# A change to a kernel

A Trainium2 kernel in raw Bass. Each change is traced through the code before it is run; then its result is given, and at the end why.

## The inputs

From the reference program:

~~~python
kernel_name = 'mk_adaln_d2_jaxref_r4_621a87'
~~~

The reference program's inputs, by name, type and shape:

~~~text
L0_attn_x: float32 [4, 1024, 256]
L0_attn_W_in: float32 [256, 1024]
L0_attn_conv_w: float32 [512, 4]
L0_attn_conv_b: float32 [512]
L0_attn_W_x: float32 [512, 33]
L0_attn_dt_w: float32 [512]
L0_attn_dt_b: float32 [512]
L0_attn_A_log: float32 [512, 16]
L0_attn_D: float32 [512]
L0_attn_W_out: float32 [512, 256]
L0_ffn_Wr: float32 [256, 8]
L0_ffn_W1: float32 [8, 256, 384]
L0_ffn_W2: float32 [8, 384, 256]
L0_ffn_W3: float32 [8, 256, 384]
L0_c: float32 [4, 256]
L0_wmod: float32 [256, 1536]
L1_attn_Wqkv: float32 [3072, 256]
L1_attn_Wo: float32 [256, 1024]
L1_ffn_gate_w: float32 [16, 256]
L1_ffn_w1: float32 [16, 256, 512]
L1_ffn_w2: float32 [16, 512, 256]
L1_c: float32 [4, 256]
L1_wmod: float32 [256, 1536]
~~~

## The kernel

This version passes the check below. Parts that the changes do not touch are left out, as marked.

~~~python
from contextlib import ExitStack
import numpy as np
import concourse.bass as bass
from concourse import mybir
ALU = mybir.AluOpType
ACT = mybir.ActivationFunctionType
F32 = mybir.dt.float32
U32, I32 = mybir.dt.uint32, mybir.dt.int32
AX_X = mybir.AxisListType.X
P = 128
B, T, E = 4, 1024, 256
TILES = B * T // P
# ... lines 13 to 15 left out
DI, NS, DC = 512, 16, 4
MD = DI // P
CH = 512
CPB = T // CH
CT = CH // P
G = 2
NG = NS // G
STEPS = NS * MD
# ... lines 24 to 53 left out
def link_on(eng, sem):
    count = [0]
    def link(ins):
        count[0] += 1
        ins.then_inc(sem, 1)
        eng.wait_ge(sem, count[0])
    return link
def finish_stats(nc, dve, link, sh, std_ready, rstd_wait):
# ... lines 62 to 68 left out
    nc.vector.scalar_tensor_tensor(out=sh.var[:], in0=sh.var[:], scalar=1.0 / E, in1=sh.dif[:],
                                   op0=ALU.mult, op1=ALU.add).then_inc(std_ready, 1)
# ... lines 71 to 93 left out
def phase_mamba(nc, d, sh):
    with ExitStack() as ctx:
        sb = lambda name, shape: ctx.enter_context(nc.sbuf_tensor(name, shape, F32))
        ps = lambda name, shape: ctx.enter_context(nc.psum_tensor(name, shape, F32))
        sem = ctx.enter_context(Semaphores(nc, "ss_"))
        CHUNKS, HALVES, GH = B * CPB, MD // 2, NS // 2
        HS, GS = 2 * NS, 4
        GC = HALVES * GH
        OWN = (1, 5)
        PE_GROUPS = (0, 2, 3, 1, 4, 6, 5, 7)
        OTHER = tuple(g for g in range(GH) if g not in OWN)
        NO, NV = len(OWN), len(OTHER)
        RING_DA, RING_DBX, RING_H, RING_B, RING_C = 4, 3, 6, 2, 3
        x_main = sb("x_main", [P, 2, DC - 1 + CH])
        tail = sb("tail", [P, MD, DC - 1])
        x_conv = sb("x_conv", [P, 2, MD, CH])
        gate = sb("gate", [P, MD + 2, CH])
# ... lines 111 to 117 stand in the diff
        own_h = sb("own_h", [P, 2, 2, CH])
        hc = sb("hc", [P, RING_H, CH])
        state = sb("state", [P, STEPS])
        d_diag = sb("d_diag", [P, MD, P])
        xn = sb("xn", [P, CT, E])
        c_t, c_act = sb("c_t", [P, 2, KE, B]), sb("c_act", [P, 2, KE, B])
        mod_t, mod_a, mod_s = sb("mod_t", [P, 2, KE, 6, B]), sb("mod_a", [P, KE, 2, B]), sb("mod_s", [P, KE, 2, B])
        taps = sh.mods[:, 0:2].rearrange("p k b e -> p (k b e)").rearrange("p (m j q) -> p m j q", m=MD, j=DC)
        a_log, off = sb("a_log", [P, MD, NS]), sb("off", [P, TILES])
        y_ps = [ps(f"y_ps{i}", [P, CH]) for i in range(2)]
        da_ps = [ps(f"da_ps{i}", [P, CH]) for i in range(RING_DA)]
        proj_ps = [ps(f"proj_ps{i}", [P, CH]) for i in range(2)]
        wmod = (hc[:].rearrange("p r t -> p (r t)").rearrange("p (k f) -> p k f", k=KE),
                dbx[:, 1:].rearrange("p r n m t -> p (r n m t)")[:, 0:KE * 6 * E].rearrange("p (k f) -> p k f", k=KE))
# ... lines 132 to 148 stand in the diff
        x_in = [sem(f"x_in{i}") for i in range(6)]
        wmod_in, small_in, main_in, z_in = [sem("wmod_in0"), sem("wmod_in1")], sem("small_in"), sem("main_in"), sem("z_in")
        block = ctx.enter_context(nc.Block())
        half_of = lambda s: s // HS
        group_of = lambda s: s % HS // GS
        is_own = lambda s: group_of(s) in OWN
        m_of = lambda s: half_of(s) * 2 + s % 2
        gate_of = lambda c, hf: gate[:, 0:2] if hf == 0 else gate[:, 2 + c % 2 * 2:4 + c % 2 * 2]
        states_of = lambda a: a.rearrange("p (o t) -> p o t", o=1)
        def scans_to(c, s):
            return c * STEPS + s + 1
        def groups_to(c, hf, g):
            return c * GC + hf * GH + g + 1
        def hc_at(c, s):
            return ((c * HALVES + half_of(s)) * NV + OTHER.index(group_of(s))) * GS + s % GS
        def own_to(c, hf, g):
            return (c * HALVES + hf) * NO + OWN.index(g) + 1
        norm_part = lambda tile: next(n for n, (a, b) in enumerate(NORM_PARTS) if tile < b)
        zeros_over = lambda tiles, wide: sh.zeros[:, 0:wide].rearrange("p (o e) -> p o e", o=1).broadcast_to([P, tiles, wide])
        @block.sync
# ... lines 169 to 175 stand in the diff
                    sp.wait_ge(S["dbx_ready"], at - RING_B + 1)
                if hf == 0 and g == 0:
                    sp.wait_ge(S["bc_stored"], c * 16 + 16)
                sp.dma_start(b_all[:, at % RING_B], d["bc_rows"][c, 2 * g:2 * g + 2].partition_broadcast(P)).then_inc(b_loaded[at % RING_B], 16)
            def load_c(c, hf, g):
                at = groups_to(c, hf, g) - 1
                if at >= RING_C:
                    back = at - RING_C
                    bc, bh, bg = back // GC, back // GH % HALVES, back % GH
                    if bg in OWN:
                        sp.wait_ge(S["own_ready"], own_to(bc, bh, bg))
                    else:
                        sp.wait_ge(S["hc_ready"], hc_at(bc, bh * HS + bg * GS + GS - 1) + 1)
                if hf == 0 and g == 0:
                    sp.wait_ge(S["bc_stored"], c * 16 + 16)
                sp.dma_start(c_all[:, at % RING_C], d["bc_rows"][c, NS + 2 * g:NS + 2 * g + 2].partition_broadcast(P)).then_inc(c_loaded[at % RING_C], 16)
            def fill(c, g):
                first_row = c * (FILL1 * P) + g * 2 * P
                part = d["slots1"][first_row:first_row + 2 * P, :].rearrange("(a p) e -> p a e", p=P)
                sp.dma_start(part, zeros_over(2, ROW)).then_inc(S["filled"], 16)
            def fill_more(c, g):
                first_row = (c * CT + g * 2) * P
                part = d["more0"][first_row:first_row + 2 * P, :].rearrange("(a p) e -> p a e", p=P)
                sp.dma_start(part, zeros_over(2, E)).then_inc(S["filled"], 16)
            def store_x(c):
                sp.wait_ge(S["out_added"], (c + 1) * 2)
                rows = d["sums0"][c * CH:(c + 1) * CH, :].rearrange("(j p) e -> p j e", p=P)
                sp.dma_start(rows, sh.x[:, c * CT:(c + 1) * CT]).then_inc(sh.x_stored, 16)
            def load_w(b):
                sp.wait_ge(S["out_done"], b * CPB * 2)
# ... lines 206 to 210 left out
            for dst, src in (
                (sh.conv_w[:], d["L0_attn_conv_w"].rearrange("(m p) j -> p m j", p=P)),
                (sh.vecs[:], d["vecs"]),
                (sh.w_x[:], d["L0_attn_W_x"].rearrange("(k p) f -> p k f", p=P)),
# ... lines 215 to 230 left out
            sp.dma_start(sh.mods[:, 2], d["mod_rows"][0, 2].partition_broadcast(P)).then_inc(S["g_in"], 16)
            sp.wait_ge(S["zeros_set"], 1)
            for rows in (d["slots1"][FILL1 * P * CHUNKS:], d["out"][B * T:], d["sums0"][B * T:], d["more0"][B * T:]):
                sp.dma_start(rows.rearrange("(a p) e -> p a e", p=P), zeros_over(rows.shape[0] // P, rows.shape[1])).then_inc(S["filled"], 16)
            for c in range(CHUNKS):
                for i in range(GC):
# ... lines 237 to 242 left out
                    elif c + 1 < CHUNKS:
# ... lines 244 to 254 left out
            sp.wait_ge(S["filled"], 16 * ((FILL1 // 2 + CT // 2) * CHUNKS + 4))
            store_x(CHUNKS - 1)
        @block.tensor
        def _(pe):
            def mod_product(l):
                pe.wait_ge(wmod_in[l], 16)
                for j in range(6):
                    for k in range(KE):
                        for kk in range(KE):
                            mm = nc.tensor.matmul(mod_ps[l][:, k, j, :], wmod[l][:, kk, j * E + k * P:j * E + (k + 1) * P], c_act[:, l, kk, :],
                                                  start=(kk == 0), stop=(kk == KE - 1))
                mm.then_inc(S["mod_done"], 1)
            def turn_mod():
                pe.wait_ge(S["mod_ready"], 2)
                for l in range(2):
                    for k in range(KE):
                        mm = nc.tensor.transpose(rows_ps[:, l, k * P:(k + 1) * P], mod_t[:, l, k].rearrange("p j b -> p (j b)"), sh.ident[:])
                mm.then_inc(S["turned_mod"], 1)
            def bank_free(c, use):
# ... lines 274 to 276 left out
                elif use in ("main0", "main1"):
                    if c == 0:
                        pe.wait_ge(S["h_set"], int(use[4]) + 1)
                    else:
                        pe.wait_ge(S["z_copied"], (c - 1) * MD + int(use[4]) + 3)
                elif use in ("main2", "main3", "bc", "delta"):
# ... lines 283 to 285 left out
                    elif c == 1 or user < 2:
                        pe.wait_ge(S["conv_done"], (c - 1) * MD + user + 1)
                    else:
                        pe.wait_ge(S["out_added"], (c - 2) * 2 + user - 1)
                elif use in ("back0", "back1"):
                    par = int(use[4])
                    if c + 1 < CHUNKS:
                        pe.wait_ge(S["raw_taken" if par else "bc_copied"], c + 2 + par)
                    else:
                        pe.wait_ge(S["out_added"], (c - 1) * 2 + par + 1)
                elif use in ("back2", "back3"):
                    if c + 2 < CHUNKS:
                        pe.wait_ge(S["conv_done"], (c + 1) * MD + int(use[4]) + 1)
                    elif c + 1 < CHUNKS:
# ... lines 300 to 302 left out
                elif use in ("z0", "z1"):
# ... lines 304 to 306 left out
                    else:
                        pe.wait_ge(S["raw_taken" if par else "bc_copied"], 1 + par)
                elif use in ("z2", "z3"):
                    if c + 1 < CHUNKS:
                        pe.wait_ge(S["h_set"], (c + 1) * KE + int(use[1]) - 1)
                    else:
                        pe.wait_ge(S["z_copied"], c * MD + int(use[1]) - 1)
                elif use in ("out0", "out1"):
                    pe.wait_ge(S["y_copied"], c * MD + int(use[3]) + 3)
            def turn(c, j):
# ... lines 317 to 320 left out
                pe.wait_ge(S["xn_ready"], n + 1)
                for k in range(KE):
                    mm = nc.tensor.transpose(proj_ps[k][:, j * P:(j + 1) * P], xn[:, n % CT, k * P:(k + 1) * P], sh.ident[:])
                mm.then_inc(S["xn_turned"], 1)
            def project(c, m):
                bank_free(c, f"main{m}" if m < MD else f"z{m - MD}")
                if m == 0:
                    pe.wait_ge(S["h_set"], (c + 1) * KE)
                    if c == 0:
                        pe.wait_ge(main_in, 16)
                if m == MD and c == 0:
                    pe.wait_ge(z_in, 16)
                for k in range(KE):
                    mm = nc.tensor.matmul(proj_ps[m % 2][:], sh.w_in[:, k, m * P:(m + 1) * P], h_in[:, c % 2, k, :],
                                          start=(k == 0), stop=(k == KE - 1))
                mm.then_inc(S["main_done" if m < MD else "z_done"], 1)
# ... lines 337 to 345 stand in the diff
                pe.wait_ge(S["y_taken"], c * MD + m + 1)
                bank = proj_ps[m % 2]
                for j in range(CT):
                    mm = nc.tensor.transpose(bank[:, j * P:(j + 1) * P], u[:, c % 2, m, j * P:(j + 1) * P], sh.ident[:])
                mm.then_inc(S["y_turned"], 1)
            def bc_product(c):
                bank_free(c, "bc")
                for k in range(MD):
                    if c == 0:
# ... lines 355 to 375 stand in the diff
                first, last = k % HS < 2, k % HS >= HS - 2
                halves = c * HALVES + hf
                if first and halves:
                    pe.wait_ge(S["y_taken"], (halves - 1) * 2 + par + 1)
                if first:
                    for j in range(CT):
                        at = slice(j * P, (j + 1) * P)
                        nc.tensor.matmul(y_ps[par][:, at], x_conv[:, c % 2, hf * 2 + par, at], d_diag[:, hf * 2 + par, :], start=(j == 0), stop=False)
                if g in OWN:
                    if i == 0:
                        pe.wait_ge(S["own_ready"], own_to(c, hf, g))
# ... lines 387 to 391 left out
                for j in range(CT):
                    at = slice(j * P, (j + 1) * P)
                    mm = nc.tensor.matmul(y_ps[par][:, at], source[:, at], sh.ident[:], start=False, stop=(last and j == CT - 1), is_transpose=True)
                mm.then_inc(done, 1)
            def out_product(c, pair):
# ... lines 397 to 399 left out
                for i in range(2):
                    j = pair * 2 + i
                    for k in range(MD):
                        nc.tensor.matmul(proj_ps[pair][:, i * E:(i + 1) * E], u[:, c % 2, k, j * P:(j + 1) * P], sh.w_out[:, k, :],
                                         start=(k == 0), stop=False)
                    mm = nc.tensor.matmul(proj_ps[pair][:, i * E:(i + 1) * E], sh.ident[:], sh.x[:, c * CT + j, :], start=False, stop=True)
                mm.then_inc(S["out_done"], 1)
# ... lines 407 to 422 left out
            for c in range(CHUNKS):
                for k in range(STEPS):
                    sum_states(c, k)
                    if k in PE_Z:
                        project(c, MD + 2 + PE_Z.index(k))
                    if c + 1 < CHUNKS:
                        if k in PE_MAIN:
                            project(c + 1, PE_MAIN.index(k))
                        if k in PE_CONV:
                            convolve(c + 1, PE_CONV.index(k))
                    if c and k in PE_BACK[0:2]:
                        turn_back(c - 1, PE_BACK.index(k) + 2)
                    if c and k in PE_OUT:
                        out_product(c - 1, PE_OUT.index(k))
                    if c + 1 < CHUNKS:
                        if k == PE_BC:
                            bc_product(c + 1)
                        if k == PE_DELTA:
                            delta_product(c + 1)
                    if k in PE_BACK[2:4]:
                        turn_back(c, PE_BACK.index(k) - 2)
                    if c + 1 < CHUNKS:
                        if k in PE_NEXT:
                            project(c + 1, MD + PE_NEXT.index(k))
                    if c + 2 < CHUNKS and k in PE_TURN:
                        turn(c + 2, PE_TURN.index(k))
# ... lines 449 to 453 left out
        def _(act):
            def deviation(n):
                at = slice(*NORM_PARTS[n])
                act.wait_ge(S["var_ready"], n + 1)
                nc.scalar.activation(sh.var[:, at], sh.var[:, at], ACT.Sqrt).then_inc(S["std_ready"], 1)
            def norm(c, j):
                n = c * CT + j
                act.wait_ge(S["norm_ready"], norm_part(n) + 1)
                if n >= CT:
                    act.wait_ge(S["xn_turned"], n - CT + 1)
                nc.scalar.activation(xn[:, n % CT, :], sh.x[:, n, :], ACT.Identity, bias=off[:, n:n + 1],
                                     scale=sh.rstd[:, n:n + 1]).then_inc(S["xn_ready"], 1)
            def take_turned(c, k):
                act.wait_ge(S["xn_turned"], (c + 1) * CT)
                if c == 0:
                    act.wait_ge(S["mod_ready"], 1)
                elif c >= 2:
                    act.wait_ge(S["z_done"], (c - 1) * MD)
                b = c // CPB
                nc.scalar.activation(h_in[:, c % 2, k, :], proj_ps[k][:], ACT.Identity, bias=mod_t[:, 0, k, 0, b:b + 1],
                                     scale=mod_t[:, 0, k, 1, b:b + 1]).then_inc(S["h_set"], 1)
            def take_main(c, m):
                at = c * MD + m
                act.wait_ge(S["main_done"], at + 1)
                if c == 0 and m >= 2:
                    act.wait_ge(S["first_conv"], m - 1)
                elif c == 1 and m < 2:
                    act.wait_ge(S["first_conv"], m + 3)
                elif c:
                    act.wait_ge(S["conv_summed"], at - MD - 1)
                head = sh.zeros[:, 0:DC - 1] if c % CPB == 0 else tail[:, m, :]
                nc.scalar.copy(x_main[:, m % 2, 0:DC - 1], head)
# ... lines 486 to 500 stand in the diff
            def silu_conv(c):
                if c == 0:
                    for m in range(MD):
                        act.wait_ge(S["first_conv"], m + 1)
                        nc.scalar.activation(x_conv[:, 0, m, :], x_conv[:, 0, m, :], ACT.Silu).then_inc(S["conv_act"], 1)
                else:
                    act.wait_ge(S["conv_done"], c * MD)
                    nc.scalar.activation(x_conv[:, c % 2], x_conv[:, c % 2], ACT.Silu).then_inc(S["conv_act"], 1)
            def take_z(c, m):
                act.wait_ge(S["z_done"], c * MD + m + 1)
                if m < 2 and c >= 1:
                    act.wait_ge(S["y_gated"], (c - 1) * HALVES + 1)
                elif m >= 2 and c >= 2:
                    act.wait_ge(S["y_gated"], (c - 1) * HALVES)
                nc.scalar.copy(gate_of(c, m // 2)[:, m % 2, :], proj_ps[m % 2][:]).then_inc(S["z_copied"], 1)
            def silu_z(c):
                act.wait_ge(S["z_copied"], (c + 1) * MD)
                both = gate[:].rearrange("p (h m) t -> p h m t", m=2)[:, 0:2 + c % 2:1 + c % 2]
                nc.scalar.activation(both, both, ACT.Silu).then_inc(S["z_act"], 1)
            def copy_bc(c):
# ... lines 521 to 527 stand in the diff
                for dst, fun in ((delta, ACT.Relu), (u, ACT.Abs)):
                    ins = nc.scalar.activation(dst[:, c % 2, m, :], proj_ps[1][:], fun, bias=sh.vecs[:, 2, m:m + 1],
                                               scale=sh.vecs[:, 1, m:m + 1])
                if m == MD - 1 or (c == 0 and m == 1):
                    ins.then_inc(S["raw_taken"], 1)
            def softplus(c, part, count):
                act.wait_ge(S["raw_taken"], count)
                nc.scalar.activation(part, part, ACT.Exp, scale=-1.0).then_inc(S["soft_chain"], 1)
                act.wait_ge(S["soft_chain"], count)
                nc.scalar.activation(part, part, ACT.Ln, bias=1.0).then_inc(S["soft_ready"], 1)
            def decay(c, s):
                m, n = m_of(s), s % HS // 2
                if c == 0 and s % HS == 0:
                    act.wait_ge(S["delta_ready"], half_of(s) + 1)
                elif s == 0:
# ... lines 543 to 550 left out
                if at >= 0:
# ... lines 552 to 554 left out
                    else:
                        act.wait_ge(S["hc_ready"], hc_at(bc, bs) + 1)
                        if bc % CPB == 0:
                            nc.scalar.copy(state[:, bs:bs + 1], da_ps[s % RING_DA][:, CH - 1:CH]).then_inc(S["states_kept"], 1)
                            act.wait_ge(S["states_kept"], hc_at(bc // CPB, bs) + 1)
                nc.scalar.activation(da_ps[s % RING_DA][:], delta[:, c % 2, m, :], ACT.Exp,
                                     scale=sh.a_neg[:, m, n:n + 1]).then_inc(S["da_ready"], 1)
            def keep_own(c, hf, g):
                first = hf * HS + g * GS
                act.wait_ge(S["scanned"], scans_to(c, first + GS - 1))
                nc.scalar.copy(state[:, first:first + GS], own_h[:].rearrange("p n m t -> p (n m) t")[:, :, CH - 1]).then_inc(S["own_kept"], 1)
            def take_y(c, m):
# ... lines 567 to 570 left out
                nc.scalar.copy(u[:, c % 2, m, :], y_ps[par][:]).then_inc(S["y_taken"], 1)
            def take_out(c, pair):
                tile = c * CT + 2 * pair
                act.wait_ge(S["out_done"], c * 2 + pair + 1)
                nc.scalar.copy(sh.x[:, tile:tile + 2, :], proj_ps[pair][:].rearrange("p (i e) -> p i e", i=2)).then_inc(S["out_added"], 1)
# ... lines 576 to 605 left out
            for c in range(CHUNKS):
                for s in range(STEPS):
                    decay(c, s)
                    for par in range(2):
                        if s == ACT_Y + par and c:
                            take_y(c - 1, 2 + par)
                        if s == HS + ACT_Y + par:
                            take_y(c, par)
                    if c % CPB == 0 and s % HS - ACT_KEEP in tuple(g * GS for g in OWN):
                        keep_own(c, half_of(s), (s % HS - ACT_KEEP) // GS)
                    if s in ACT_Z:
                        take_z(c, 2 + ACT_Z.index(s))
                    if s == ACT_SILU:
# ... lines 619 to 624 left out
                    if s in ACT_BACK[2:4]:
                        take_back(c, ACT_BACK.index(s) - 2)
                    if c + 1 < CHUNKS:
                        if s in ACT_MAIN:
                            take_main(c + 1, ACT_MAIN.index(s))
                        if s in ACT_CONV:
                            take_conv(c + 1, ACT_CONV.index(s))
                    if c and s in ACT_BACK[0:2]:
                        take_back(c - 1, ACT_BACK.index(s) + 2)
                    if c and s in ACT_OUT:
                        take_out(c - 1, ACT_OUT.index(s))
                    if c + 1 < CHUNKS:
                        if s == ACT_BC:
                            copy_bc(c + 1)
                        if s in ACT_RAW:
                            take_raw(c + 1, ACT_RAW.index(s))
                        if s == ACT_SOFT:
                            softplus(c + 1, u[:, (c + 1) % 2], c + 3)
                        if s in ACT_NEXT:
                            take_z(c + 1, ACT_NEXT.index(s))
                    if c + 2 < CHUNKS:
                        if s in ACT_XN:
                            norm(c + 2, ACT_XN.index(s))
                        if s in ACT_TURN:
                            take_turned(c + 2, ACT_TURN.index(s))
# ... lines 650 to 656 left out
        def _(pool):
            def product(c, hf, g):
# ... lines 659 to 661 left out
                elif hf == 0 and g == 0:
# ... lines 663 to 668 left out
                pair = u[:, c % 2, 2 * hf:2 * hf + 2, :].rearrange("p (o m) t -> p o m t", o=1).broadcast_to([P, 2, 2, CH])
                rows = b_all[:, at % RING_B].rearrange("p n (o t) -> p n o t", o=1).broadcast_to([P, 2, 2, CH])
                nc.gpsimd.tensor_tensor(dbx[:, at % RING_DBX], pair, rows, ALU.mult).then_inc(S["dbx_ready"], 1)
            def own_output(c, hf, g):
# ... lines 673 to 677 left out
                rows = c_all[:, at % RING_C].rearrange("p n (o t) -> p n o t", o=1).broadcast_to([P, 2, 2, CH])
# ... lines 679 to 682 left out
            def scale_out(b):
                pool.wait_ge(S["w_loaded"], b * 16 + 16)
                if b == 0:
                    pool.wait_ge(S["g_in"], 16)
                g_a = sh.mods[:, 2, b, :].rearrange("p (o e) -> p o e", o=1).broadcast_to([P, MD, E])
                nc.gpsimd.tensor_tensor(sh.w_out[:], sh.w_out[:], g_a, ALU.mult).then_inc(S["w_ready"], 1)
            def multiply_u(c):
                pool.wait_ge(S["delta_ready"], c + 2)
                nc.gpsimd.tensor_tensor(u[:, c % 2], delta[:, c % 2], x_conv[:, c % 2], ALU.mult).then_inc(S["u_ready"], 1)
            def gate_y(c, hf):
                pool.wait_ge(S["y_copied"], (c * HALVES + hf + 1) * 2)
                if hf == 0:
                    pool.wait_ge(S["z_act"], c + 1)
                pair = u[:, c % 2, 2 * hf:2 * hf + 2, :]
                nc.gpsimd.tensor_tensor(pair, pair, gate_of(c, hf), ALU.mult).then_inc(S["y_gated"], 1)
            nc.gpsimd.memset(sh.ident[:], 0.0).then_inc(S["ident_set"], 1)
            pool.wait_ge(S["ident_set"], 1)
# ... lines 700 to 709 stand in the diff
                    hf, g = i // GH, i % GH
                    product(c, hf, g)
                    if c % CPB == 1 and i == POOL_W:
                        scale_out(c // CPB)
                    if g - POOL_OWN in OWN:
                        own_output(c, hf, g - POOL_OWN)
                    if c and i == POOL_GATE[0]:
                        gate_y(c - 1, 1)
                    if i == POOL_GATE[1]:
                        gate_y(c, 0)
                    if c + 1 < CHUNKS and i == POOL_DELTA:
                        finish_delta(c + 1)
                    if c + 1 < CHUNKS and i == POOL_U:
# ... lines 723 to 725 left out
        def _(dve):
            def convolve(m, j):
                xm, w, bank = x_main[:, m % 2, j:j + CH], sh.conv_w[:, m, j:j + 1], proj_ps[m % 2][:]
                if j == 0:
                    dve.wait_ge(S["main_copied"], m + 1)
                else:
                    dve.wait_ge(S["conv_chain"], m * (DC - 2) + j)
                out = x_conv[:, 0, m, :] if j == DC - 2 else bank
                ins = nc.vector.scalar_tensor_tensor(out=out, in0=xm, scalar=w, in1=bank, op0=ALU.mult, op1=ALU.add)
                ins.then_inc(S["conv_chain"] if j < DC - 2 else S["first_conv"], 1)
            def first_delta(hf):
# ... lines 737 to 740 left out
                nc.vector.tensor_tensor(u[:, 0, pair], delta[:, 0, pair], x_conv[:, 0, pair], ALU.mult).then_inc(S["u_ready"], 1)
            link_norm, link_mod = link_on(dve, S["norm_chain"]), link_on(dve, S["mod_chain"])
            def variance(n):
# ... lines 744 to 750 left out
                nc.vector.scalar_tensor_tensor(out=var, in0=var, scalar=1.0 / E, in1=dif, op0=ALU.mult, op1=ALU.add).then_inc(S["var_ready"], 1)
            def finish_norm(n):
                at = slice(*NORM_PARTS[n])
                mean, var, rstd = sh.mean[:, at], sh.var[:, at], sh.rstd[:, at]
                dve.wait_ge(S["std_ready"], n + 1)
                link_norm(nc.vector.reciprocal(rstd, var))
                nc.vector.scalar_tensor_tensor(out=off[:, at], in0=mean, scalar=-0.5, in1=rstd, op0=ALU.mult, op1=ALU.mult).then_inc(S["norm_ready"], 1)
            def part_stats(a, b):
                for i in range(a, b):
                    ins = nc.vector.bn_stats(sh.stats[:, i, :], sh.x[:, i, :])
                link_norm(ins)
# ... lines 762 to 776 left out
            def scan(c, s):
# ... lines 778 to 789 left out
                if is_own(s):
# ... lines 791 to 793 left out
                    elif before >= 0:
# ... lines 795 to 802 left out
                    dve.wait_ge(S["summed"], v + 1 - RING_H)
                if s % GS == 0:
                    dve.wait_ge(c_loaded[at % RING_C], 16 * (at // RING_C + 1))
                nc.vector.tensor_tensor(hc[:, v % RING_H, :], da_ps[s % RING_DA][:], c_all[:, at % RING_C, s % GS // 2, :],
                                        ALU.mult).then_inc(S["hc_ready"], 1)
            def out_stats(c, pair):
                dve.wait_ge(S["out_added"], c * 2 + pair + 1)
                for i in range(2):
                    tile = c * CT + 2 * pair + i
                    nc.vector.bn_stats(sh.stats[:, tile, :], sh.x[:, tile, :])
            dve.wait_ge(x_in[0], 16)
            part_stats(0, CT)
# ... lines 815 to 823 stand in the diff
                nc.vector.tensor_scalar(d_diag[:, m, :], sh.ident[:], sh.vecs[:, 3, m:m + 1], None, ALU.mult).then_inc(S["diag_set"], 1)
            for m in range(MD):
                for j in range(DC - 1):
                    convolve(m, j)
            dve.wait_ge(x_in[1], 16)
            part_stats(CT, TPB)
            variance(1)
            dve.wait_ge(S["a_exp"], 1)
            nc.vector.tensor_scalar(sh.a_neg[:], a_log[:], -1.0, None, ALU.mult).then_inc(S["a_set"], 1)
            for hf in range(HALVES):
                first_delta(hf)
            finish_norm(1)
# ... lines 836 to 841 left out
            for c in range(CHUNKS):
                for s in range(STEPS):
# ... lines 844 to 846 left out
                    if c == 0 and s == DVE_RSTD:
                        finish_norm(2)
                    if c:
                        for pair, at in enumerate(DVE_OUT):
# ... lines 851 to 855 left out
def phase_route(nc, d, sh):
    NE = EXPERTS0
    RT = 4
    with ExitStack() as ctx:
        sb = lambda name, shape, dt=F32: ctx.enter_context(nc.sbuf_tensor(f"rt_{name}", shape, dt))
        ps = lambda name, shape: ctx.enter_context(nc.psum_tensor(f"rt_{name}", shape, F32))
# ... lines 862 to 885 left out
        before = sb("before", [P, NE, TILES])
# ... lines 887 to 899 left out
        (mods_in, gate_in, var_ready, std_ready, chain, half_ready, row_ready, row_turned, turn_copied, logits_done,
         logits_copied, consts_ready, score_ready, masks_ready, ranked, gap_ready, exp_ready, meta_ready, meta_stored, lane_hot, block_hot, block_set, held_done,
         pool_chain) = (
            sem(n) for n in ("mods_in gate_in var_ready std_ready chain half_ready row_ready row_turned turn_copied logits_done "
                             "logits_copied consts_ready score_ready masks_ready ranked gap_ready exp_ready "
                             "meta_ready meta_stored lane_hot block_hot block_set held_done pool_chain").split())
# ... lines 906 to 908 left out
        def _(sp):
            load_mods(sp, d, sh, 0, 1, mods_in)
            sp.dma_start(gate_w[:], d["L0_ffn_Wr"].rearrange("(k p) n -> p k n", p=P)).then_inc(gate_in, 16)
            with sp.Fori(0, B) as b:
                for th in range(CPB):
                    sp.wait_ge(row_ready, b * TPB + (th + 1) * CT + 4)
                    rows = d["rows0"][bass.ds(b * T + th * CH, CH), 0:E].rearrange("(j p) e -> p j e", p=P)
# ... lines 916 to 927 left out
        def _(pool):
# ... lines 929 to 944 left out
            of_token = lambda b: token[:, b * TPB:(b + 1) * TPB].rearrange("p (k t o) -> p k t o", k=1, o=1).broadcast_to([P, 2, TPB, TILES0])
# ... lines 946 to 949 left out
        def _(act):
            act.wait_ge(var_ready, 1)
            nc.scalar.activation(sh.var[:], sh.var[:], ACT.Sqrt).then_inc(std_ready, 1)
            with act.Fori(0, B) as b:
                for j in range(TPB):
                    act.wait_ge(row_turned, b * TPB + j + 1 + TPB)
                    act.wait_ge(logits_done, b * TPB + j + 1)
                    nc.scalar.copy(h_tr[:, j % RT], turned[j % RT][:]).then_inc(turn_copied, 1)
                act.wait_ge(logits_done, b * TPB + TPB + RT)
                nc.scalar.copy(logits[:, bass.ds(b * TPB, TPB), :], logit_ps[:]).then_inc(logits_copied, 1)
# ... lines 960 to 1006 left out
        def _(dve):
            link = link_on(dve, chain)
            finish_stats(nc, dve, link, sh, var_ready, std_ready)
# ... lines 1010 to 1015 left out
            over = lambda a: a.rearrange("p (t o) -> p t o", o=1).broadcast_to([P, TILES, NE])
# ... lines 1017 to 1054 left out
            link(nc.vector.tensor_tensor(cand[:], rank[:], offs[:].rearrange("p (o e) -> p o e", o=1).broadcast_to([P, TILES, NE]), ALU.add))
# ... lines 1056 to 1062 left out
            wide = lambda a, b, n: a[:, :, b * TPB:(b + 1) * TPB].rearrange("p k (t o) -> p k t o", o=1).broadcast_to([P, 2, TPB, n])
            every = lambda a, n: a[:].rearrange("p (k t o) -> p k t o", k=1, t=1).broadcast_to([P, 2, TPB, n])
# ... lines 1065 to 1077 left out
def phase_experts0(nc, d, sh):
    U = 4
    with ExitStack() as ctx:
        sb = lambda name, shape: ctx.enter_context(nc.sbuf_tensor(f"e0_{name}", shape, F32))
        ps = lambda name, shape: ctx.enter_context(nc.psum_tensor(f"e0_{name}", shape, F32))
# ... lines 1083 to 1096 left out
        x_turned, x_copied, h_done, silu_done, prod_done, p_turned, p_copied, y_done, y_copied, steps_set, weight_chain, gate_chain = (
            sem(n) for n in "x_turned x_copied h_done silu_done prod_done p_turned p_copied y_done y_copied steps_set weight_chain gate_chain".split())
# ... lines 1099 to 1189 left out
        def _(act):
            def copy_x(j, r):
# ... lines 1192 to 1194 left out
                nc.scalar.copy(xt[:, r % 2], x_ps[:]).then_inc(x_copied, 1)
# ... lines 1196 to 1257 left out
def phase_experts1(nc, d, sh):
    S1 = CAP1 // P
    HALF = CAP1 // 2
    with ExitStack() as ctx:
        sb = lambda name, shape: ctx.enter_context(nc.sbuf_tensor(f"e1_{name}", shape, F32))
        ps = lambda name, shape: ctx.enter_context(nc.psum_tensor(f"e1_{name}", shape, F32))
# ... lines 1264 to 1279 left out
        mods_in, consts_ready, steps_set, meta_chain, gate_chain, rows_set, added = (
            sem(n) for n in "mods_in consts_ready steps_set meta_chain gate_chain rows_set added".split())
        x_turned, x_copied, h_done, h_act, y_done, y_copied = (sem(n) for n in "x_turned x_copied h_done h_act y_done y_copied".split())
# ... lines 1283 to 1295 left out
        def _(sp):
            sp.dma_start(sh.mods[:, 2], d["mod_rows"][1, 5].partition_broadcast(P)).then_inc(mods_in, 16)
            def load(e, r, q):
# ... lines 1299 to 1304 left out
                one = bass.ds(e, 1)
                sp.dma_start(w1[:, r], d["L1_ffn_w1"][one].rearrange("o (k p) f -> p (o k) f", p=P)).then_inc(w1_in[r], 16)
                sp.dma_start(w2[:, r], d["L1_ffn_w2"][one].rearrange("o (m p) f -> p (o m) f", p=P)).then_inc(w2_in[r], 16)
# ... lines 1308 to 1434 left out
def phase_attention(nc, d, sh):
    R = 2
    SCALE = float(1.0 / np.sqrt(np.float32(DH)))
# ... lines 1438 to 1441 left out
    with ExitStack() as ctx:
        sb = lambda name, shape: ctx.enter_context(nc.sbuf_tensor(f"at_{name}", shape, F32))
        ps = lambda name, shape: ctx.enter_context(nc.psum_tensor(f"at_{name}", shape, F32))
# ... lines 1445 to 1450 left out
        h_b = sb("h_b", [P, CPB, KE, CH])
# ... lines 1452 to 1463 left out
        qk_ps = ps("qk_ps", [P, CH])
# ... lines 1465 to 1469 left out
        chances, cand, rank, both, iota_e, scores = (sb(n, [P, TPB, NE]) for n in "chances cand rank both iota_e scores".split())
        mask = sb("mask", [P, 2, TPB, NE])
        run_on, plus, before = (sb(n, [P, NE, TPB]) for n in "run_on plus before".split())
        so_far, offs, spare = sb("so_far", [P, NE]), sb("offs", [P, NE]), sb("spare", [P, 1])
        top, slot, valid = (sb(n, [P, 2, TPB]) for n in "top slot valid".split())
        idx, wsum = sb("idx", [P, 2, TPB]), sb("wsum", [P, TPB])
        x_first = [sem(f"x_first{th}") for th in range(CPB)]
        names = ("x_in summed route_in stats2_in stats2_chain var2_ready std2_ready rstd2_ready r_half_ready r_row_ready r_turned_done "
                 "r_turn_copied logits_done chances_ready pick_chain masks_ready ranked rank_taken consts_ready slots_ready scattered rows_left "
                 "mods_in pos_in w_o_in stats_in stats_chain var_ready std_ready rstd_ready half_ready row_ready row_turned "
                 "h_copied later_set qk_done qk_ready scored masked max_taken bias_ready exp_done inverted "
                 "x_stored normed turned0 turned1 copied0 copied1 pv_done attn_ready out_done out_added chain").split()
        S = {n: sem(n) for n in names}
# ... lines 1483 to 1495 left out
        def _(sp):
            for th in range(CPB):
                at = slice(th * CT, (th + 1) * CT)
                sp.dma_start(sh.x[:, at], d["sums0"][th * CH:(th + 1) * CH, :].rearrange("(j p) e -> p j e", p=P)).then_inc(x_first[th], 16)
                sp.dma_start(more[:, at], d["more0"][th * CH:(th + 1) * CH, :].rearrange("(j p) e -> p j e", p=P)).then_inc(x_first[th], 16)
# ... lines 1501 to 1549 left out
        def bank(n):
            return s_ps[n // 2 % 2][:, (n % 2) * CH:(n % 2 + 1) * CH]
# ... lines 1552 to 1554 left out
        def _(pe):
            for name in ("qk_done", "qk_ready", "out_added", "pv_done", "attn_ready", "copied0", "copied1", "h_copied"):
# ... lines 1557 to 1591 left out
            def batch(b, first_batch, last_batch):
                def project(h, i):
# ... lines 1594 to 1596 left out
                    elif i >= 4:
# ... lines 1598 to 1607 left out
                def score(n):
# ... lines 1609 to 1613 left out
                    for part in range(i // CT + 1):
                        end = min((i + 1) * P, (part + 1) * CH)
                        last = nc.tensor.matmul(s_ps[n % 2][:, part * CH:end], qk[:, h % 2, 0, i * P:(i + 1) * P],
                                                qk[:, h % 2, 1, part * CH:end], start=True, stop=True)
# ... lines 1618 to 1637 left out
                def output(t):
                    if t >= 4:
                        pe.wait_ge(S["out_added"], b * TPB + t - 2)
# ... lines 1641 to 1643 left out
                    last.then_inc(S["out_done"], 1)
                pe.wait_ge(S["h_copied"], b * TPB + TPB + 1)
                pe.wait_ge(S["out_added"], b * TPB + 1)
# ... lines 1647 to 1683 left out
        def _(act):
# ... lines 1685 to 1688 left out
            def copy_pair(rb, pair):
                act.wait_ge(S["r_turned_done"], rb * PAIRS + pair + 1)
                nc.scalar.copy(r_turned, qk_ps[:].rearrange("p (j k t) -> p j k t", j=2, k=KE)).then_inc(S["r_turn_copied"], 1)
            def chance(rb, pair):
                act.wait_ge(S["logits_done"], rb * PAIRS + pair + 1)
                nc.scalar.activation(chances[:, 2 * pair:2 * pair + 2, :], qk_ps[:, 0:2 * NE].rearrange("p (j e) -> p j e", j=2),
                                     ACT.Exp, scale=-1.0).then_inc(S["chances_ready"], 1)
            def copy_rows(nb, j):
# ... lines 1697 to 1699 left out
                nc.scalar.copy(h_b[:, j // CT, :, (j % CT) * P:(j % CT + 1) * P],
# ... lines 1701 to 1704 left out
            def batch(b, first_batch, last_batch):
                def exponential(n):
# ... lines 1707 to 1711 left out
                    nc.scalar.activation(probs[:, n % 3, 0:(i + 1) * P], s_ps[n % 2][:, 0:(i + 1) * P], ACT.Exp,
                                         bias=small[:, n % 4, 1:2], scale=SCALE, accum_out=small[:, n % 4, 2:3]).then_inc(S["exp_done"], 1)
                def copy_turned(n):
                    i = n % TPB
                    for half in range(i // CT + 1):
# ... lines 1717 to 1720 left out
                        nc.scalar.copy(pt[:, n % 2, half * CT:half * CT + m, :], pt_ps[half][:, 0:m, :]).then_inc(S[f"copied{half}"], 1)
# ... lines 1722 to 1743 left out
        def _(dve):
# ... lines 1745 to 1754 left out
            def variance(nb, which=""):
# ... lines 1756 to 1759 left out
                def link(ins):
                    count[0] += 1
                    ins.then_inc(S[f"stats{which}_chain"], 1)
# ... lines 1763 to 1787 left out
            def linked(rb, ins):
                link_count[0] += 1
                ins.then_inc(S["pick_chain"], 1)
                dve.wait_ge(S["pick_chain"], rb * ROUTE_OPS + link_count[0])
            over = lambda a: a.rearrange("p (t o) -> p t o", o=1).broadcast_to([P, TPB, NE])
# ... lines 1793 to 1821 left out
            def slots(rb):
                v = nc.vector
                dve.wait_ge(S["rank_taken"], rb + 1)
                linked(rb, v.tensor_tensor(cand[:], rank[:], offs[:].rearrange("p (o e) -> p o e", o=1).broadcast_to([P, TPB, NE]), ALU.add))
# ... lines 1826 to 1866 left out
            def batch(b, first_batch, last_batch):
                def take_piece(h, i):
# ... lines 1869 to 1871 left out
                    if i < 4:
                        nc.vector.tensor_tensor(qk[:, h % 2, i // 2, (i % 2) * CH:(i % 2 + 1) * CH], piece_bank(h, i),
                                                pos[:, (i % 2) * CH:(i % 2 + 1) * CH], ALU.add).then_inc(S["qk_ready"], 1)
# ... lines 1875 to 1930 left out
                for t in range(TPB):
                    tile = b * TPB + t
                    dve.wait_ge(S["out_done"], tile + 1)
                    nc.vector.tensor_tensor(gated[:, t % 2, :], bank(t)[:, 0:E], sh.mods[:, 2, b, :], ALU.mult).then_inc(S["out_added"], 1)
                    dve.wait_ge(S["out_added"], tile + 2)
# ... lines 1936 to 1948 left out
def program(nc, d):
    sh = Shared()
    with ExitStack() as ctx:
        sb = lambda name, shape, dt=F32: ctx.enter_context(nc.sbuf_tensor(name, shape, dt))
        sh.x = sb("x", [P, TILES, E])
        sh.mods = sb("mods", [P, 3, B, E])
        sh.ident = sb("ident", [P, P])
        sh.stats = sb("stats", [P, TILES, 6])
        sh.mean, sh.var, sh.rstd, sh.dif = (sb(name, [P, TILES]) for name in ("mean", "var", "rstd", "dif"))
        sh.slot_of = sb("slot_of", [P, 2, TILES], U32)
        sh.weight = sb("weight", [P, 2, TILES])
        with ExitStack() as first_block:
            sl = lambda name, shape: first_block.enter_context(nc.sbuf_tensor(name, shape, F32))
            sh.zeros = sl("zeros", [P, ROW])
# ... lines 1963 to 1969 stand in the diff
            sh.x_stored = ctx.enter_context(Semaphores(nc, "xo_"))("stored")
            phase_mamba(nc, d, sh)
        sh.w_qkv = sb("w_qkv", [P, KE, HEADS, 3, DH])
        sh.att_w_in = ctx.enter_context(Semaphores(nc, "aw_"))("loaded")
        with ExitStack() as second_block:
            sw = lambda name, shape, dt=F32: second_block.enter_context(nc.sbuf_tensor(name, shape, dt))
            sh.owner_i, sh.owner = sw("owner_i", [P, TILES0], I32), sw("owner", [P, TILES0])
            sh.gather_i, sh.add_i = sw("gather_i", [P, TILES0], U32), sw("add_i", [P, TILES0], U32)
            sh.later = sw("later", [P, B - 1, TILES0])
            sh.w13 = sw("w13", [P, EXPERTS0, 2, KE, H0])
            sh.w2_0 = sw("w2_0", [P, EXPERTS0, MH0, E])
# ... lines 1981 to 1987 left out
_SCRATCH = {
    "mod_rows": [2, 6, B, E],
    "bc_rows": [B * CPB, 2 * NS, CH],
# ... lines 1991 to 1995 left out
def lay_out(inputs):
# ... lines 1997 to 2000 left out
    vecs = np.stack([get("L0_attn_conv_b"), get("L0_attn_dt_w"), get("L0_attn_dt_b"), get("L0_attn_D")])
    arrays["vecs"] = np.ascontiguousarray(vecs.reshape(4, MD, P).transpose(2, 0, 1))
# ... lines 2003 to 2025 left out
~~~

## The check

Each version is built for the chip and then run in the instruction-level simulator with its race detector on. The run must end, and the outputs must be finite and agree with the reference within bounds. A version can fail by a data race, a semaphore race, a deadlock, NaN or inf, wrong values, a read of memory that it has not written, or a refusal by the build. The simulator fills memory that was never written with NaN and refuses most reads of bytes that still belong to an earlier tile. The race detector takes semaphore waits and drains, with what follows from them, as order. Queue order serves between TensorE's matmuls and transposes, except in the row-tile case below; on another engine it does not order a compute instruction's write after an earlier compute instruction's read, whatever the distance. It also counts as data races, when nothing orders them, two engines on one PSUM bank and 32-partition quadrant, reads included; two matmuls from different row tiles of one tiling mode into one bank and quadrant; and two Pool instructions in which different Q7 cores both read or both write the same 16 partitions, the cores being counted from each operand's start partition. A wait on an engine's compute instruction covers its earlier compute instructions. Most reads of SBUF or PSUM bytes last written under another tensor's name are refused, padding included.

## Change 1, to the kernel above

~~~diff
--- before.py
+++ after.py
@@ -111,7 +111,7 @@
         delta = sb("delta", [P, 2, MD, CH])
         u = sb("u", [P, 2, MD, CH])
         h_in = sb("h_in", [P, 2, KE, CH])
-        bc_sb = sb("bc_sb", [P, CH])
+        bc_sb, one = sb("bc_sb", [1 + 2 * NS, CH]), sb("one", [1, P])
         b_all = sb("b_all", [P, RING_B, 2, CH])
         c_all = sb("c_all", [P, RING_C, 2, CH])
         dbx = sb("dbx", [P, RING_DBX, 2, 2, CH])
@@ -132,17 +132,17 @@
         mod_ps = [da_ps[3][:, l * 256:l * 256 + KE * 6 * B].rearrange("p (k j b) -> p k j b", k=KE, j=6) for l in range(2)]
         rows_ps = da_ps[2][0:6 * B].rearrange("p (l e) -> p l e", l=2)
         mod_rows = own_h[0:6 * B].rearrange("p n m t -> p (n m t)")[:, 0:2 * E].rearrange("p (l e) -> p l e", l=2)
-        PE_OUT, PE_Z, PE_MAIN, PE_DELTA, PE_BC, PE_NEXT, PE_TURN = (29, 30), (0, 1), (5, 6, 13, 14), 32, 33, (48, 49), (50, 51, 52, 54)
+        PE_OUT, PE_Z, PE_MAIN, PE_DELTA, PE_BC, PE_NEXT, PE_TURN = (29, 30), (0, 1), (5, 6, 13, 14), 37, 32, (48, 49), (50, 51, 52, 54)
         PE_BACK, PE_CONV, ACT_CONV, ACT_BACK = (20, 21, 40, 41), (8, 9, 18, 19), (14, 15, 25, 26), (28, 29, 48, 49)
         ACT_Y, ACT_OUT, ACT_Z, ACT_MAIN, ACT_SILU = 2, (34, 35), (4, 5), (11, 12, 20, 21), 33
-        ACT_RAW, ACT_SOFT, ACT_BC, ACT_NEXT, ACT_XN, ACT_TURN = (37, 39, 41, 44), 46, 42, (53, 54), (51, 53, 55, 59), (62, 63)
+        ACT_RAW, ACT_SOFT, ACT_BC, ACT_NEXT, ACT_XN, ACT_TURN = (39, 41, 43, 45), 47, 36, (53, 54), (51, 53, 55, 59), (62, 63)
         DVE_OUT, DVE_RSTD, ACT_KEEP = (33, 62), 40, 5
         POOL_W, POOL_GATE, POOL_DELTA, POOL_U, POOL_OWN = 1, (8, 13), 13, 15, 2
         NORM_PARTS = ((0, CT), (CT, TPB), (TPB, TILES))
         names = ("main_done main_copied conv_chain first_conv conv_summed conv_done conv_act taps_set z_done z_copied z_act bc_done delta_done bc_copied bc_stored raw_taken "
                  "soft_chain soft_ready delta_ready u_ready da_ready dbx_ready scanned states_kept own_kept hc_ready own_ready summed own_summed "
                  "y_taken y_turned y_copied y_gated diag_set w_loaded w_ready c_in c_ready a_in a_exp a_set zeros_set ident_set mod_done mod_chain mod_ready turned_mod mod_copied mod_stored "
-                 "norm_chain norm_ready var_ready std_ready xn_ready xn_turned h_set wx_set g_in out_done out_added head_set filled").split()
+                 "norm_chain norm_ready var_ready std_ready xn_ready xn_turned h_set one_set g_in out_done out_added head_set filled").split()
         S = {n: sem(n) for n in names}
         b_loaded = [sem(f"b_loaded{i}") for i in range(RING_B)]
         c_loaded = [sem(f"c_loaded{i}") for i in range(RING_C)]
@@ -169,7 +169,7 @@
         def _(sp):
             def store_rows(c):
                 sp.wait_ge(S["bc_copied"], c + 1)
-                sp.dma_start(d["bc_rows"][c], bc_sb[0:2 * NS, :]).then_inc(S["bc_stored"], 16)
+                sp.dma_start(d["bc_rows"][c], bc_sb[1:1 + 2 * NS, :]).then_inc(S["bc_stored"], 16)
             def load_b(c, hf, g):
                 at = groups_to(c, hf, g) - 1
                 if at >= RING_B:
@@ -337,9 +337,10 @@
             def convolve(c, m):
                 pe.wait_ge(S["main_copied"], c * MD + m + 1)
                 if c == 1 and m == 0:
-                    pe.wait_ge(S["taps_set"], MD * DC)
-                for j in range(DC):
-                    mm = nc.tensor.matmul(proj_ps[m % 2][:], taps[:, m, j, :], x_main[:, m % 2, j:j + CH], start=(j == 0), stop=(j == DC - 1))
+                    pe.wait_ge(S["taps_set"], MD * (DC - 1))
+                for j in range(DC - 1):
+                    mm = nc.tensor.matmul(proj_ps[m % 2][:], taps[:, m, j, :], x_main[:, m % 2, j:j + CH], start=False, stop=(j == DC - 2),
+                                          skip_group_check=True)
                 mm.then_inc(S["conv_summed"], 1)
             def turn_back(c, m):
                 bank_free(c, f"back{m}")
@@ -355,21 +356,15 @@
                         pe.wait_ge(S["conv_act"], k + 1)
                     elif k == 0:
                         pe.wait_ge(S["conv_act"], c + MD)
-                    mm = nc.tensor.matmul(proj_ps[0][0:2 * NS, :], sh.w_x[:, k, 1:1 + 2 * NS], x_conv[:, c % 2, k, :],
+                    mm = nc.tensor.matmul(proj_ps[0][0:1 + 2 * NS, :], sh.w_x[:, k, :], x_conv[:, c % 2, k, :],
                                           start=(k == 0), stop=(k == MD - 1))
                 mm.then_inc(S["bc_done"], 1)
             def delta_product(c):
                 bank_free(c, "delta")
                 if c == 0:
-                    pe.wait_ge(S["wx_set"], 1)
-                for k in range(MD):
-                    if c == 0:
-                        pe.wait_ge(S["conv_act"], k + 1)
-                    elif k == 0:
-                        pe.wait_ge(S["conv_act"], c + MD)
-                    mm = nc.tensor.matmul(proj_ps[1][:], sh.w_delta[:, k, :], x_conv[:, c % 2, k, :],
-                                          start=(k == 0), stop=(k == MD - 1))
-                mm.then_inc(S["delta_done"], 1)
+                    pe.wait_ge(S["one_set"], 1)
+                pe.wait_ge(S["bc_copied"], c + 1)
+                nc.tensor.matmul(proj_ps[1][:], one[:], bc_sb[0:1, :], start=True, stop=True).then_inc(S["delta_done"], 1)
             def sum_states(c, k):
                 hf, g, i = k // HS, PE_GROUPS[k % HS // GS], k % GS
                 par = i % 2
@@ -486,15 +481,13 @@
                 ins = nc.scalar.copy(x_main[:, m % 2, DC - 1:], proj_ps[m % 2][:])
                 if c % CPB == 0:
                     ins = nc.scalar.copy(tail[:, m, :], proj_ps[m % 2][:, CH - DC + 1:])
-                if c == 0:
-                    ins.then_inc(S["head_set"], 1)
-                    act.wait_ge(S["head_set"], m + 1)
-                    ins = nc.scalar.activation(proj_ps[m % 2][:], proj_ps[m % 2][:], ACT.Identity, bias=sh.vecs[:, 0, m:m + 1],
-                                               scale=sh.conv_w[:, m, DC - 1:DC])
-                ins.then_inc(S["main_copied"], 1)
+                ins.then_inc(S["head_set"], 1)
+                act.wait_ge(S["head_set"], at + 1)
+                nc.scalar.activation(proj_ps[m % 2][:], proj_ps[m % 2][:], ACT.Identity, bias=sh.vecs[:, 0, m:m + 1],
+                                     scale=sh.conv_w[:, m, DC - 1:DC]).then_inc(S["main_copied"], 1)
             def take_conv(c, m):
                 act.wait_ge(S["conv_summed"], (c - 1) * MD + m + 1)
-                nc.scalar.activation(x_conv[:, c % 2, m, :], proj_ps[m % 2][:], ACT.Identity, bias=sh.vecs[:, 0, m:m + 1]).then_inc(S["conv_done"], 1)
+                nc.scalar.copy(x_conv[:, c % 2, m, :], proj_ps[m % 2][:]).then_inc(S["conv_done"], 1)
             def take_back(c, m):
                 act.wait_ge(S["y_turned"], c * MD + m + 1)
                 nc.scalar.copy(u[:, c % 2, m, :], proj_ps[m % 2][:]).then_inc(S["y_copied"], 1)
@@ -521,7 +514,8 @@
                 act.wait_ge(S["bc_done"], c + 1)
                 if c:
                     act.wait_ge(S["bc_stored"], c * 16)
-                nc.scalar.copy(bc_sb[0:2 * NS, :], proj_ps[0][0:2 * NS, :]).then_inc(S["bc_copied"], 1)
+                    act.wait_ge(S["delta_done"], c)
+                nc.scalar.copy(bc_sb[:], proj_ps[0][0:1 + 2 * NS, :]).then_inc(S["bc_copied"], 1)
             def take_raw(c, m):
                 if m == 0:
                     act.wait_ge(S["delta_done"], c + 1)
@@ -700,10 +694,11 @@
             nc.gpsimd.affine_select(out=sh.ident[:], in_=sh.ident[:], compare_op=ALU.not_equal, fill=1.0, base=0,
                                     pattern=[[-1, P]], channel_multiplier=1).then_inc(S["ident_set"], 1)
             nc.gpsimd.memset(sh.zeros[:], 0.0).then_inc(S["zeros_set"], 1)
+            nc.gpsimd.memset(one[:], 1.0).then_inc(S["one_set"], 1)
             pool.wait_ge(S["ident_set"], 2)
             pool.wait_ge(small_in, 48)
             for m in range(MD):
-                for j in range(DC):
+                for j in range(DC - 1):
                     nc.gpsimd.tensor_scalar(taps[:, m, j, :], sh.ident[:], sh.conv_w[:, m, j:j + 1], None, ALU.mult).then_inc(S["taps_set"], 1)
             for c in range(CHUNKS):
                 for i in range(GC):
@@ -815,9 +810,6 @@
             variance(0)
             dve.wait_ge(small_in, 48)
             dve.wait_ge(S["ident_set"], 2)
-            for k in range(MD):
-                ins = nc.vector.tensor_copy(sh.w_delta[:, k, :], sh.w_x[:, k, 0:1].broadcast_to([P, P]))
-            ins.then_inc(S["wx_set"], 1)
             finish_norm(0)
             finish_mod(0)
             for m in range(MD):
@@ -1963,7 +1955,6 @@
             sh.w_in = sl("w_in", [P, KE, 2 * DI])
             sh.w_out = sl("w_out", [P, MD, E])
             sh.w_x = sl("w_x", [P, MD, 1 + 2 * NS])
-            sh.w_delta = sl("w_delta", [P, MD, P])
             sh.conv_w = sl("conv_w", [P, MD, DC])
             sh.vecs = sl("inner_vecs", [P, 4, MD])
             sh.a_neg = sl("a_neg", [P, MD, NS])
~~~

### Trace

1. The hunks in order.
 - `bc_sb` becomes `[33, CH]`; new `one` `[1, P]`.
 - Schedule: PE_DELTA 32 to 37, PE_BC 33 to 32, ACT_RAW (37,39,41,44) to (39,41,43,45), ACT_SOFT 46 to 47, ACT_BC 42 to 36. Semaphore `wx_set` becomes `one_set`.
 - `store_rows` reads `bc_sb[1:33]`.
 - PE `convolve` runs 3 taps with `start=False` on `proj_ps[m % 2]`; the `taps_set` wait falls to MD * 3.
 - `bc_product` writes 33 rows of `proj_ps[0]`. `delta_product` becomes one K=1 matmul from `one` and `bc_sb[0:1]` into `proj_ps[1]`, after waits on `one_set` and `bc_copied`; its `conv_act` waits go.
 - `take_main` does the seed activation for every chunk, with `head_set` at + 1; `take_conv` is a plain copy.
 - `copy_bc` copies 33 rows and adds a `delta_done` wait.
 - Pool sets `one` and builds 3 taps per m; DVE's `w_delta` copies go, and so does the tensor.

2. Does the seeded accumulation find the right bits? `project(c, m)` writes all 512 columns and 128 partitions of `proj_ps[m % 2]`, k=0 with start. All bits of the bank end set. ACT then overwrites the data in place; the Trainium skill's PSUM page says that ScalarE writes leave the bits alone, and that a matmul without `first_mm` adds where the bit is set. Between project (k = 5, 6, 13, 14) and convolve (8, 9, 18, 19), the printed loop puts no other user on those banks. The sum is w3*x + bias + three taps, with the bias added once, and `take_conv` no longer adds it.

3. `head_set` counts: c=0 gives 1..4 and c=1, m=0 waits for at + 1 = 5, the fifth increment. At c=7, m=3 the wait is 32 and 32 increments exist. The reads of the bank into `x_main` and `tail` finish before the in-place write, and `main_copied`, now on that activation, covers the copies ahead of it. Pool's 4 * 3 = 12 increments of `taps_set` match the wait.

4. New operands. `one[:]` is SBUF fp32 [1,128] as stationary, and `bc_sb[0:1]` is [1,512] moving. Both start on partition 0, and the output is one 2 KiB bank. Pool's memset writes `one`, and `one_set` is waited for before the first use. `proj_ps[0][0:33]` starts on partition 0, as does `bc_sb[:]`. In bytes, `one` adds 512 per partition and `w_delta` gives back 4*128*4 = 2048, so the space shrinks at the point where both live.

5. `bc_sb` reuse: `copy_bc(c)` overwrites after `bc_stored` c*16 (the DMA's full count) and `delta_done` c (the matmul's read of row 0). For c=1 these are 16 and 1. `act.wait_ge(S["delta_done"], c)` closes the overwrite hazard.

6. Prologue for chunk 0: `delta_product(0)` now needs `bc_copied` 1, so `bc_product(0)` and `copy_bc(0)` must come first. The prologue lines of both engines are left out, and no claim rests on them.

7. Steady loop, c=0, chunk 1's bc. PE at k=32 runs `sum_states(0, 32)`, which needs `y_taken` 1 from ACT's s=34, then `bc_product(1)`, which needs `conv_act` 5 from s=33. ACT reaches `copy_bc(1)` at s=36 and waits for `bc_done` 2. PE's k=32 uses group PE_GROUPS[0] = 0, i = 0, which is state 32, and its decay is issued by s=32. ACT's s=36 can therefore be served.

8. Same test for delta: can PE reach `delta_product(1)` before ACT waits on it? PE runs it at k=37, after `sum_states(0, 37)`. From `hf, g, i = k // HS, PE_GROUPS[k % HS // GS], k % GS`: hf = 1, 5 // 4 = 1, g = PE_GROUPS[1] = 2, i = 1. That is state 32 + 2*4 + 1 = 41, not 37, because the own group 1 is summed later. Group 2 is not in OWN, so the source is the `hc` ring, entry (0*2+1)*6 + 1 = 7 groups, 7*4 + 1 = 29.

9. When is entry 29 written? DVE makes it with `tensor_tensor(hc[:, v % RING_H, :], da_ps[s % RING_DA][:], ...)` for s=41, and `da_ps[1]` must hold state 41, which needs ACT's `decay(0, 41)`. The printed ACT loop calls `decay(c, s)` at the head of trip s, with no lead. Thus k=37 needs ACT to have entered trip 41. The exact `hc_ready` wait in `sum_states` stands in left-out lines, but PE's read of entry 29 has to follow its write; even k=36, state 40, needs trip 40.

10. What does ACT wait for before trip 41? At s=39 (ACT_RAW[0]) it calls `take_raw(1, 0)`, whose `if m == 0: act.wait_ge(S["delta_done"], c + 1)` asks for 2. The second increment comes from `delta_product(1)` at PE k=37. ACT holds at s=39; decays 40 and 41 are not issued; DVE cannot make entries 28 and 29; PE stops at k=36 or 37 before `delta_product`. That is a cycle.

11. Could the mapping be misread? The other pairs test it. PE_MAIN 5 is state 9, with ACT_MAIN 11. PE_CONV 8 is state 12, with ACT_CONV 14. PE_BACK 40 is group 3, state 44, with ACT_BACK 48. Each ACT trip lies past the needed state. The old delta pair was k=32 (state 32) with trip 37. The new pair needs state 41 but waits at trip 39, the only one that falls short. No ring gives slack, since decay 41 has simply not been issued.

12. Remaining places: `back0` waits for `bc_copied` c + 2 and `back1` for `raw_taken` c + 3; for c=0 these are 2 and 3, matching the increments, though they lie beyond the stop. Bank 1 before delta needs `out_added`, given at ACT s=35 for c >= 1.

13. Weighing: seed bits, buffer reuse and operand legality close. The cycle ACT s=39 → PE k=37 → DVE state 41 → ACT s=41 occurs in chunk 0 on every schedule, as each queue obeys its waits in order. If the hidden prologue order were also wrong, the outcome would be the same class. The forecast is a deadlock.

Verdict before the run: it deadlocks (chance of passing: 4 in 100).

### Result

The version deadlocked.

~~~text
DeadlockException: Deadlock detected!
simulate(): machine quiescent with 33 timeline(s) still parked — deadlock:
  core 0 I-1047: parked on SemWait { wait: SyncWait { sync_type: semaphore, id: 126, ant_name: Some("ss_hc_ready"), wait_mode: sem_ge_imm, wait_value: Some(29), wait_reg: None }, receive_overhead_ns: 29 }
  core 0 I-132: parked on SemWait { wait: SyncWait { sync_type: semaphore, id: 127, ant_name: Some("ss_own_ready"), wait_mode: sem_ge_imm, wait_value: Some(3), wait_reg: None }, receive_overhead_ns: 0 }
  core 0 I-4572: parked on SemWait { wait: SyncWait { sync_type: semaphore, id: 113, ant_name: Some("ss_delta_done"), wait_mode: sem_ge_imm, wait_value: Some(2), wait_reg: None }, receive_overhead_ns: 8 }
[cut]
~~~

## Trying a fix

Steps 9 and 10 found it: PE parks on `ss_hc_ready` 29, entry 28, at k=36; another timeline parks on `ss_delta_done` 2, ACT's wait at s=39. The list is cut. `delta_product` must precede k=36: trip 35 needs only state 35, while ACT_RAW keeps its trips.

~~~diff
--- before.py
+++ after.py
@@ -133,5 +133,5 @@
         rows_ps = da_ps[2][0:6 * B].rearrange("p (l e) -> p l e", l=2)
         mod_rows = own_h[0:6 * B].rearrange("p n m t -> p (n m t)")[:, 0:2 * E].rearrange("p (l e) -> p l e", l=2)
-        PE_OUT, PE_Z, PE_MAIN, PE_DELTA, PE_BC, PE_NEXT, PE_TURN = (29, 30), (0, 1), (5, 6, 13, 14), 37, 32, (48, 49), (50, 51, 52, 54)
+        PE_OUT, PE_Z, PE_MAIN, PE_DELTA, PE_BC, PE_NEXT, PE_TURN = (29, 30), (0, 1), (5, 6, 13, 14), 35, 32, (48, 49), (50, 51, 52, 54)
         PE_BACK, PE_CONV, ACT_CONV, ACT_BACK = (20, 21, 40, 41), (8, 9, 18, 19), (14, 15, 25, 26), (28, 29, 48, 49)
         ACT_Y, ACT_OUT, ACT_Z, ACT_MAIN, ACT_SILU = 2, (34, 35), (4, 5), (11, 12, 20, 21), 33
~~~

At k=35 PE has summed state 35 and waits for `bc_copied`, given at ACT trip 36, before the `delta_done` wait of trip 39. Trip 36 needs `bc_product` from k=32 and no sum beyond k=35; bank 1 is released by trip 35 for later chunks. Counts and space stay the same. The parked waits show that chunk 0's prologue completed. What remains is a race or wrong value behind the stop, or a left-out wait; a pass is likely. Chance of passing: 85 in 100.

The patched version passed the check.

The run confirms that this fault is gone and no other showed; the patched version was not run on a chip. The patch cures the cycle and keeps the change. "trip 35 needs only state 35" is too narrow: `delta_product` also waits for `bc_copied` from ACT's trip 36. The forecast's bank 1 release and trip 36's needs partly rest on left-out lines. PE gives up running sums 36 and 37 ahead of that product. Starting `ACT_RAW` at trip 43 with `PE_DELTA` left at 37 would also break this cycle, since `decay(0, 41)` and `decay(0, 42)` are issued before it; that was not run.

## Why change 1 failed

Each engine's queue obeys its waits in order, so a wait of ACT for a PE product has to come after every decay that PE's earlier sums need. Before the change `PE_DELTA` was 32, whose sum takes state 32, and ACT waited at trip 37; that margin protected these lines. With 37 the sums ahead of the product reached into group 2. A chip would hang too; the Trainium skill's page on debugging hangs names an unsatisfiable set of semaphore waits as a cause.

The trace in hindsight. The forecast was right. Steps 8 to 10 decided it, and they hold: k = 37 turns into state 41, which is set against trip 39. Step 10 left "k=36 or 37" open; the message settles it as k = 36. Step 9 rested on a left-out `sum_states` wait, which the message confirms. Step 6 left the prologue open, and the stop inside the loop shows that it completed. The patched version keeps the seeding, the K=1 matmul and the `bc_sb` waits of steps 2 to 5, and its pass speaks for them together.

To carry over. When a change moves an instruction group to another trip of one engine's loop, map that trip and the trips ahead of it through any reordering such as `PE_GROUPS` to the newest state that any of them needs. Check that the other engine issues that state before its wait for the moved group.
